# A change to a kernel

A Trainium2 kernel in raw Bass. Each change is traced through the code before it is run; then its result is given, and at the end why.

## The inputs

From the reference program:

~~~python
kernel_name = 'mk_gnn_resnorm_d1_gnn_r32_2a2f4e'
_drawn_inputs = setup_inputs
def setup_inputs(seed: int=0):
    np.random.seed(seed)
    _w = jnp.asarray
    def _rec_inputs():
        import jax
        import jax.numpy as jnp
        _gk = jax.random.key(seed)
        x = -0.000202 + 1 * jax.random.normal(jax.random.fold_in(_gk, 1), (50000, 64), jnp.float32)
        _s = jax.random.randint(jax.random.fold_in(_gk, 2), (25000,), 0, 50000, jnp.int32)
        _d = jax.random.randint(jax.random.fold_in(_gk, 3), (25000,), 0, 50000, jnp.int32)
        _loop = jnp.arange(50000, dtype=jnp.int32)
        src = jnp.concatenate([_s, _d, _loop])
        dst = jnp.concatenate([_d, _s, _loop])
        _o = jnp.argsort(dst, stable=True)
        src = src[_o]
        dst = dst[_o]
        return (x, src, dst)
    x, src, dst = _rec_inputs()
    def _L0_gnn_setup():
        import jax, jax.numpy as jnp
        import numpy as np
        N_NODES = 3125
        N_EDGES = 50000
        D = 64
        def _ngcf_conv(x, W1, W2, src, dst, n_nodes):
            ones = jnp.ones(src.shape[0], dtype=x.dtype)
            deg_out = jnp.clip(jax.ops.segment_sum(ones, src, num_segments=n_nodes), 1.0)
            deg_in = jnp.clip(jax.ops.segment_sum(ones, dst, num_segments=n_nodes), 1.0)
            norm = jax.lax.rsqrt(deg_out[src] * deg_in[dst])
            h_src = x[src]
            h_dst = x[dst]
            msg = (h_src @ W1 + h_src * h_dst @ W2) * norm[:, None]
            agg = jax.ops.segment_sum(msg, dst, num_segments=n_nodes)
            return x @ W1 + agg
        key = jax.random.key(seed)
        ks = jax.random.split(key, 8)
        s = 1.0 / np.sqrt(D)
        return {'x': jax.random.normal(ks[0], (N_NODES, D), dtype=jnp.float32), 'edge_src': jax.random.randint(ks[1], (N_EDGES,), 0, N_NODES, dtype=jnp.int32), 'edge_dst': jax.random.randint(ks[2], (N_EDGES,), 0, N_NODES, dtype=jnp.int32), 'W1_1': jax.random.normal(ks[3], (D, D), dtype=jnp.float32) * s, 'W2_1': jax.random.normal(ks[4], (D, D), dtype=jnp.float32) * s, 'W1_2': jax.random.normal(ks[5], (D, D), dtype=jnp.float32) * s, 'W2_2': jax.random.normal(ks[6], (D, D), dtype=jnp.float32) * s}
    _L0_gnn_all = _L0_gnn_setup()
    _L0_gnn_in = {k: v for k, v in _L0_gnn_all.items() if k in ('W1_1', 'W2_1', 'W1_2', 'W2_2')}
    del _L0_gnn_all
    return {'x': x, 'src': src, 'dst': dst, 'L0_gnn_W1_1': _L0_gnn_in['W1_1'], 'L0_gnn_W2_1': _L0_gnn_in['W2_1'], 'L0_gnn_W1_2': _L0_gnn_in['W1_2'], 'L0_gnn_W2_2': _L0_gnn_in['W2_2']}
def setup_inputs(seed=0):
    import zlib
    import numpy as np
    out = dict(_drawn_inputs(seed))
    spreads = {}
    factors = {}
    for name, (base, spread) in spreads.items():
        noise = np.random.default_rng([zlib.crc32(name.encode()), seed]).standard_normal(out[name].shape)
        drawn = base * np.exp(spread * noise) if base else spread * noise
        out[name] = jnp.asarray(drawn.astype(out[name].dtype))
    for name, factor in factors.items():
        out[name] = (out[name] * factor).astype(out[name].dtype)
    return out
~~~

## The kernel

This version passes the check below. Parts that the changes do not touch are left out, as marked.

~~~python
from contextlib import ExitStack
import numpy as np
import concourse.bass as bass
from concourse import mybir
P = 128
N_NODES, D, N_EDGES = 50000, 64, 100000
EPS = 1e-5
F32 = mybir.dt.float32
I32 = mybir.dt.int32
F16 = mybir.dt.float16
BF16 = mybir.dt.bfloat16
ALU = mybir.AluOpType
ACT = mybir.ActivationFunctionType
AX = mybir.AxisListType
TILES = 392
FULL_TILES = N_NODES // P
LAST_ROWS = N_NODES - FULL_TILES * P
ROW = D + 1
# ... lines 19 to 50 left out
def prepare(nc, x, src, dst, tables, keepers):
    k = keepers
    with ExitStack() as ctx:
        def sb(name, shape, dt=F32):
            return ctx.enter_context(nc.sbuf_tensor("a_" + name, shape, dt))
        def sem(name):
            return ctx.enter_context(nc.semaphore("a_" + name))
# ... lines 58 to 81 left out
        root, square = sb("root", [P, TILES]), sb("square", [P, TILES])
# ... lines 83 to 85 left out
        padded, num_made, dst_in, src_in, w_in = sem("padded"), sem("num_made"), sem("dst_in"), sem("src_in"), sem("w_in")
        built, consts, zero_out = sem("built"), sem("consts"), sem("zero_out")
        made, kept_made, float_made, shifted_made, number_made = (sem(n) for n in ("made", "kept_made", "float_made", "shifted_made", "number_made"))
        base_made, base_up, carry_made, carry_down = sem("base_made"), sem("base_up"), sem("carry_made"), sem("carry_down")
        ints_made, halves_made, turned, copied, rel_made, checked = (sem(n) for n in (
            "ints_made", "halves_made", "turned", "copied", "rel_made", "checked"))
        hots_made, spread_made, piece_placed, added = sem("hots_made"), sem("spread_made"), sem("piece_placed"), sem("added")
        number16_made, differed, deg_made, root_made, norm_step, norm_made = (sem(n) for n in (
            "number16_made", "differed", "deg_made", "root_made", "norm_step", "norm_made"))
        tail_made, table_out = sem("tail_made"), sem("table_out")
        x_in = [sem(f"x_in{i}") for i in range(len(X_LOADS) + 1)]
# ... lines 97 to 108 left out
        def _(sp):
# ... lines 110 to 112 left out
            sp.dma_start(d_i[FULL_RUNS:FULL_RUNS + 1, 0:RUN + 1], dst[FULL_RUNS * RUN:(FULL_RUNS + 1) * RUN + 1].unsqueeze(0)).then_inc(dst_in, 16)
            sp.dma_start(d_i[EP - 1:EP, 0:LAST_RUN], dst[(EP - 1) * RUN:N_EDGES].unsqueeze(0)).then_inc(dst_in, 16)
            def load(i):
                a, b = X_LOADS[i]
                sp.dma_start(k.xh[:, a:b, 0:D], x_full[:, a:b, :]).then_inc(x_in[i], 16)
# ... lines 118 to 121 left out
            sp.dma_start(k.xh[0:LAST_ROWS, FULL_TILES, 0:D], x[FULL_TILES * P:N_NODES, :]).then_inc(x_in[-1], 16)
# ... lines 123 to 129 left out
            for l in range(2):
                sp.dma_start(tables[l][0:1, :], zero[0:1, 0:(ROW, D)[l]]).then_inc(zero_out, 16)
            for n, (a, b) in enumerate(NORM_TILES):
# ... lines 133 to 138 left out
                sp.dma_start(table[:, a * ROW:b * ROW], k.xh[:, a:b, :].rearrange("p t d -> p (t d)")).then_inc(table_out, 16)
# ... lines 140 to 143 left out
        def _(pool):
# ... lines 145 to 166 left out
            G.tensor_scalar(number_h, number, float(LOW), 1.0 / 64, ALU.add, ALU.mult).then_inc(number_made, 1)
# ... lines 168 to 181 left out
        def _(pe):
# ... lines 183 to 190 left out
            nc.tensor.matmul(bank[7][0:EP, 0:1], carry_row[0:1, 0:EP], k.ones[0:1, 0:1], start=True, stop=True).then_inc(carry_down, 1)
# ... lines 192 to 235 left out
        def _(act):
            A = nc.scalar.activation
# ... lines 238 to 240 left out
            act.dma_start(s_i[FULL_RUNS:FULL_RUNS + 1, :], src[FULL_RUNS * RUN:(FULL_RUNS + 1) * RUN].unsqueeze(0)).then_inc(src_in, 16)
            act.dma_start(s_i[EP - 1:EP, 0:LAST_RUN], src[(EP - 1) * RUN:N_EDGES].unsqueeze(0)).then_inc(src_in, 16)
            def copy(a):
                act.wait_ge(turned, a + 1)
                A(COPIES[a][:, :], half(a)[:, 0:RAWS], ACT.Copy).then_inc(copied, 1)
            act.wait_ge(dst_in, 48)
            A(node_f, d_i[:, 0:RUN], ACT.Copy).then_inc(float_made, 1)
            act.wait_ge(ints_made, 1)
            A(lane, lane_i, ACT.Copy).then_inc(halves_made, 1)
            act.wait_ge(ints_made, 2)
            A(col, col_i, ACT.Copy, scale=1.0 / P).then_inc(halves_made, 1)
            copy(0)
            act.wait_ge(ints_made, 3)
            A(stile, stile_i, ACT.Identity, bias=k.ones[0:EP, :]).then_inc(halves_made, 1)
            act.wait_ge(ints_made, 4)
            A(slane, slane_i, ACT.Identity, bias=k.ones[0:EP, :]).then_inc(halves_made, 1)
            copy(2)
            act.wait_ge(ints_made, 5)
            A(low, low_i, ACT.Identity, bias=k.ones[0:EP, :]).then_inc(halves_made, 1)
            for a in range(3, 6):
                copy(a)
            for n, (a, b) in enumerate(NORM_TILES):
                act.wait_ge(added, NORM_FRAMES[n] + 1)
                A(k.number16[:, a + 1:b + 1], node_grid[:, BACK + a:BACK + b], ACT.Copy).then_inc(number16_made, 1)
                act.wait_ge(deg_made, n + 1)
                A(root[:, a:b], k.deg[:, a:b], ACT.Sqrt).then_inc(root_made, 1)
        @block.vector
        def _(dve):
# ... lines 269 to 278 left out
            V.memset(k.xh[:, FULL_TILES:TILES, :], 0.0).then_inc(tail_made, 1)
            V.memset(k.eps[:, :], EPS)
            V.memset(k.tally[:, :], 0.0)
# ... lines 282 to 293 left out
            step(V.scalar_tensor_tensor(ahead, tile_i, float(CAP), kb, ALU.mult, ALU.subtract))
# ... lines 295 to 301 left out
            step(V.scalar_tensor_tensor(drop_i, step_up, 0.0, is_self, ALU.not_equal, ALU.mult))
# ... lines 303 to 312 left out
            def hots(i):
# ... lines 314 to 317 left out
                V.tensor_tensor(hot[i % 3][:, :, 0:nb * w].rearrange("q l (b p) -> q l b p", b=nb), lanes[:, :, 0:w].unsqueeze(2).to_broadcast([P, P, nb, w]),
                                by_raw(lane_t, f, b0, nb).unsqueeze(1).to_broadcast([P, P, nb, w]), ALU.is_equal).then_inc(hots_made, 1)
            def spreads(f):
# ... lines 321 to 323 left out
                rel = by_raw(rel_t, f).unsqueeze(1).to_broadcast(shape)
                if f:
                    dve.wait_ge(spread_made, f)
                V.tensor_tensor(wide(near_s), rel, win_s[:, FRAME_SHIFT[f]:FRAME_SHIFT[f] + WIN, 0:w].unsqueeze(2).to_broadcast(shape), ALU.is_equal)
                step(V.tensor_tensor(wide(near_n), rel, win_n[:, :, 0:w].unsqueeze(2).to_broadcast(shape), ALU.is_equal))
                if f >= 2:
                    dve.wait_ge(piece_placed, LAST_PIECE[f - 2] + 1)
                for a in range(4):
                    last = V.tensor_tensor(wide(spread[f % 2][:, a]), wide((near_s, near_n)[a == 3]), by_raw(value_t[a], f).unsqueeze(1).to_broadcast(shape), ALU.mult)
# ... lines 333 to 345 left out
            def norms(i):
                a, b = NORM_TILES[i]
                r, q, d = root[:, a:b], square[:, a:b], k.deg[:, a:b]
                dve.wait_ge(root_made, i + 1)
                step(V.reciprocal(r, r))
                step(V.tensor_tensor(q, r, r, ALU.mult))
                step(V.tensor_tensor(q, q, d, ALU.mult))
                step(V.tensor_scalar(q, q, -0.5, 1.5, ALU.mult, ALU.add))
                V.tensor_tensor(k.xh[:, a:b, D], r, q, ALU.mult).then_inc(norm_made, 1)
            def row_numbers(a, b):
                step(V.scalar_tensor_tensor(row_f[:, a:b], k.grid[:, 1, BACK + a:BACK + b], float(TILES), k.grid[:, 0, BACK + a:BACK + b], ALU.mult, ALU.add))
# ... lines 357 to 370 left out
            for f in range(1, 6):
# ... lines 372 to 377 left out
                if f - 2 in NORM_FRAMES:
                    norms(NORM_FRAMES.index(f - 2))
# ... lines 380 to 386 left out
            norms(2)
# ... lines 388 to 392 left out
            norms(3)
# ... lines 394 to 398 left out
            norms(4)
            norms(5)
BATCH = [8] * 49 + [4, 2]
FIRST = [sum(BATCH[:b]) for b in range(len(BATCH) + 1)]
BATCHES = len(BATCH)
GROUP = [(t, t + 8) for t in range(0, TILES - 8, 8)] + [(TILES - 8, TILES - 4), (TILES - 4, TILES)]
GROUPS = len(GROUP)
GN = 8
RING = 4
BANKS = 3
COUNTED = [[b for b in range(48) if b % 4 != 3], [b for b in range(48) if b % 4 == 3] + [48, 49, 50]]
COUNT_AT = [{b: b for b in COUNTED[0] if b < 45}, {b: b for b in COUNTED[1] if b < 45}]
for l, late in enumerate(([45, 46], [47, 48, 49, 50])):
# ... lines 412 to 418 stand in the diff
    return max(b for b in range(BATCHES) if FIRST[b] <= chunk)
BEGINS = [CAP * a // P for a, _ in GROUP]
ENDS = [batch_of(min(CHUNKS - 1, (CAP * (b - 1) + REACH - 1) // P)) for _, b in GROUP]
GROUP_OF = [g for g, (a, b) in enumerate(GROUP) for _ in range(a, b)]
def ended(s):
    return [g for g in range(GROUPS) if ENDS[g] == s]
def layer(nc, l, x, out, tables, flag, keepers):
    k = keepers
    with ExitStack() as ctx:
        def sb(name, shape, dt=F32):
            return ctx.enter_context(nc.sbuf_tensor(f"c{l}_" + name, shape, dt))
        def sem(name):
            return ctx.enter_context(nc.semaphore(f"c{l}_" + name))
        def ps(name, shape):
            return ctx.enter_context(nc.psum_tensor(f"c{l}_" + name, shape, F32))
        row = (ROW, D)[l]
        rows = sb("rows", [P, RING, 8, row])
        rest, lo = sb("rest", [P, 2, 8, D]), sb("lo", [P, 2, 8, D], BF16)
        sel = sb("sel", [P, 2, 8, 4 * P], BF16)
# ... lines 438 to 444 stand in the diff
        else:
            res, z, sq = sb("res", [P, 3, GN, D]), sb("z", [P, 4, GN, D]), sb("sq", [P, GN, D])
            total, var, std, rstd = (sb(n, [P, 4, GN]) for n in ("total", "var", "std", "rstd"))
            differs, totals, bad = sb("differs", [P, TILES], F16), sb("totals", [1, 4]), sb("bad", [1, 4])
        p_sum = [ps(f"sum{i}", [P, GN, D]) for i in range(BANKS)]
        p_out = [ps(f"out{i}", [P, GN, D]) for i in range(2)]
        p_turn = [ps(f"turn{i}", [P, 4, P]) for i in range(2)]
        split, sel_made, summed, own_made, scaled_made, sums_made, uv_made, turned, uvt_made, multiplied = (sem(n) for n in (
            "split", "sel_made", "summed", "own_made", "scaled_made", "sums_made", "uv_made", "turned", "uvt_made", "multiplied"))
# ... lines 454 to 469 stand in the diff
        def landed(eng, b):
            eng.wait_ge(gathered[b % RING], 16 * sum(BATCH[b % RING:b + 1:RING]))
        def wide(g):
            return GROUP[g][1] - GROUP[g][0]
        @block.sync
        def _(sp):
# ... lines 476 to 482 stand in the diff
                n = min(b, FULL_TILES) - a
                sp.dma_start(res[:, g % 3, 0:n], x_full[:, a:a + n, :]).then_inc(res_in[g % 3], 16)
                if b > FULL_TILES:
                    sp.dma_start(res[0:LAST_ROWS, g % 3, n], x[FULL_TILES * P:N_NODES, :]).then_inc(res_in[g % 3], 16)
# ... lines 487 to 508 stand in the diff
            for b in range(BATCHES):
                done(pool, (rows_scaled, summed)[l], b - RING + 1)
                for i in range(BATCH[b]):
                    c = FIRST[b] + i
                    nc.gpsimd.indirect_dma_start(out=rows[:, b % RING, i], out_offset=None, in_=tables[l],
                                                 in_offset=bass.IndirectOffsetOnAxis(ap=k.row_i[:, c:c + 1], axis=0)).then_inc(gathered[b % RING], 16)
        @block.tensor
        def _(pe):
            def add_up(b):
                pe.wait_ge(sel_made, b + 1)
                pe.wait_ge(split, b + 1)
                for i in range(BATCH[b]):
                    c = FIRST[b] + i
                    for g in range(GROUPS):
                        if BEGINS[g] == c:
                            done(pe, uv_made, g - BANKS + 1)
                    for n, t in enumerate(band(c)):
                        g = GROUP_OF[t]
                        first = c == BEGINS[g] and t == GROUP[g][0]
                        for q, part in enumerate((top(parts[:, b % part_ring, i]), top(rest[:, b % 2, i]), lo[:, b % 2, i])):
                            last = nc.tensor.matmul(p_sum[g % BANKS][:, t - GROUP[g][0], :], sel[:, b % 2, i, n * P:(n + 1) * P], part,
                                                    start=first and q == 0, stop=q == 2, skip_group_check=True)
                last.then_inc(summed, 1)
            def count(b):
                pe.wait_ge(hots_made, COUNTS[l].index(b) + 1)
                for i in range(BATCH[b]):
                    last = nc.tensor.matmul(k.p_count[:, 0:TILES], hot_l[:, i], hot_t[:, i], start=l == 0 and b == COUNTS[0][0] and i == 0,
                                            stop=l == 1 and b == COUNTS[1][-1] and i == BATCH[b] - 1, skip_group_check=True)
                last.then_inc(counted, 1)
# ... lines 538 to 543 stand in the diff
            def turn(g):
                pe.wait_ge(uv_made, g + 1)
                done(pe, uvt_made, g)
# ... lines 547 to 564 stand in the diff
            def add_own(g):
                a, b = GROUP[g]
                done(act, sums_made, g - 1)
                for t in range(a, b):
                    last = A(own[:, g % 2, t - a, :], k.xh[:, t, 0:D], ACT.Copy, scale=k.xh[:, t, D:ROW])
                last.then_inc(own_made, 1)
            def scale(g):
                a, b = GROUP[g]
                act.wait_ge(sums_made, g + 1)
                for t in range(a, b):
                    last = A(p_sum[g % BANKS][:, t - a, :], p_sum[g % BANKS][:, t - a, :], ACT.Copy, scale=k.xh[:, t, D:ROW])
                last.then_inc(scaled_made, 1)
            def turned_back(g):
                act.wait_ge(turned, g + 1)
                done(act, multiplied, g - 1)
                w = wide(g)
                for h in range(0, w, 4):
                    last = A(uvt[:, g % 2, h:h + 4, :], p_turn[h // 4][:, :, :], ACT.Copy)
                last.then_inc(uvt_made, 1)
            def relu(g):
                a, b = GROUP[g]
# ... lines 586 to 597 stand in the diff
                done(act, var_made, g)
                A(sq[:, 0:wide(g)], z[:, g % 4, 0:wide(g)], ACT.Square).then_inc(squared, 1)
            def deviate(g):
                act.wait_ge(var_made, g + 1)
# ... lines 602 to 631 stand in the diff
            n_steps = [0]
            def step(ins):
                n_steps[0] += 1
                ins.then_inc(step_made, 1)
                dve.wait_ge(step_made, n_steps[0])
            def select(b):
                done(dve, summed, b - 1)
                for i in range(BATCH[b]):
                    c = FIRST[b] + i
                    t, w = band(c)[0], P * len(band(c))
                    a = P * t % LOW
                    last = V.tensor_scalar(sel[:, b % 2, i, 0:w], k.place[:, a:a + w], k.grid[:, 2, BACK + c:BACK + c + 1], None, ALU.is_equal)
                last.then_inc(sel_made, 1)
            def cut(b):
                n, j = BATCH[b], b % 2
                landed(dve, b)
                done(dve, summed, b - 1)
                whole = parts[:, b % part_ring, 0:n]
                if l == 0:
                    V.tensor_tensor(whole, rows[:, b % RING, 0:n, 0:D], rows[:, b % RING, 0:n, D:ROW].to_broadcast([P, n, D]), ALU.mult).then_inc(rows_scaled, 1)
                    dve.wait_ge(rows_scaled, b + 1)
                high = whole.rearrange("p c d -> p (c d)")
                V.tensor_tensor(rest[:, j, 0:n].rearrange("p c d -> p (c d)"), high, top(high), ALU.subtract).then_inc(rest_made, 1)
                dve.wait_ge(rest_made, b + 1)
                low = rest[:, j, 0:n].rearrange("p c d -> p (c d)")
                V.tensor_tensor(lo[:, j, 0:n].rearrange("p c d -> p (c d)"), low, top(low), ALU.subtract).then_inc(split, 1)
            def hots(b):
                i = COUNTS[l].index(b)
                n, c = BATCH[b], FIRST[b]
                done(dve, counted, i)
# ... lines 662 to 666 left out
            def join(g):
                w, bank = wide(g), p_sum[g % BANKS]
                dve.wait_ge(own_made, g + 1)
                dve.wait_ge(summed, ENDS[g] + 1)
                V.tensor_tensor(bank[:, 0:w], bank[:, 0:w], own[:, g % 2, 0:w], ALU.add).then_inc(sums_made, 1)
            def norms(g):
                a, b = GROUP[g]
                return k.xh[:, a:b, D:ROW].to_broadcast([P, b - a, D])
            def scale(g):
                bank = p_sum[g % BANKS][:, 0:wide(g)]
                dve.wait_ge(sums_made, g + 1)
                V.tensor_tensor(bank, bank, norms(g), ALU.mult).then_inc(scaled_made, 1)
            def scaled_rows(g):
# ... lines 680 to 693 stand in the diff
                h = k.xh[:, a:b, 0:D]
                dve.wait_ge(scaled_made, g + 1)
                done(dve, turned, g - 1)
                V.tensor_tensor(uv[:, j, 0:w, 0, :], bank[:, 0:w], h, ALU.add)
                V.tensor_tensor(uv[:, j, 0:w, 1, :], bank[:, 0:w], h, ALU.mult).then_inc(uv_made, 1)
            def centre(g):
                w, j, r = wide(g), g % 4, g % 3
                dve.wait_ge(multiplied, g + 1)
                dve.wait_ge(res_in[r], 16 * (g // 3 + 1) + 16 * (g == GROUPS - 1))
                done(dve, y_made, g - 3)
                V.tensor_tensor(z[:, j, 0:w], res[:, r, 0:w], p_out[g % 2][:, 0:w], ALU.add).then_inc(z_made, 1)
                dve.wait_ge(z_made, g + 1)
                V.tensor_reduce(total[:, j, 0:w], z[:, j, 0:w], AX.X, ALU.add).then_inc(total_made, 1)
                dve.wait_ge(total_made, g + 1)
                V.scalar_tensor_tensor(z[:, j, 0:w], total[:, j, 0:w].unsqueeze(2).to_broadcast([P, w, D]), -1.0 / D, z[:, j, 0:w],
                                       ALU.mult, ALU.add).then_inc(centred, 1)
            def vary(g):
                w, j = wide(g), g % 4
                dve.wait_ge(squared, g + 1)
                V.tensor_reduce(var[:, j, 0:w], sq[:, 0:w], AX.X, ALU.add).then_inc(var_made, 1)
            def deviate(g):
                dve.wait_ge(std_made, g + 1)
                V.reciprocal(rstd[:, g % 4], std[:, g % 4]).then_inc(rstd_made, 1)
            def check():
# ... lines 718 to 721 left out
                V.tensor_reduce(k.tally[:, 0:1], checks[:, :], AX.X, ALU.add)
                V.tensor_reduce(k.tally[:, 1:2], filled[:, :], AX.X, ALU.add)
                V.tensor_reduce(k.tally[:, 2:3], here[:, :], AX.X, ALU.add)
            def verdict():
                dve.wait_ge(counted, len(COUNTS[1]))
                V.memset(differs[:, FULL_TILES:TILES], 0.0)
                step(V.scalar_tensor_tensor(differs[:, 0:FULL_TILES], k.p_count[:, 0:FULL_TILES], 1.0, k.deg[:, 0:FULL_TILES], ALU.add, ALU.not_equal))
                last = slice(FULL_TILES, FULL_TILES + 1)
                step(V.scalar_tensor_tensor(differs[0:LAST_ROWS, last], k.p_count[0:LAST_ROWS, last], 1.0, k.deg[0:LAST_ROWS, last], ALU.add, ALU.not_equal))
                V.tensor_reduce(k.tally[:, 3:4], differs[:, :], AX.X, ALU.add).then_inc(tally_made, 1)
            def verdict_end():
                dve.wait_ge(tallied, 1)
                step(V.tensor_copy(totals[:, :], k.p_count[0:1, 400:404]))
                for c, want in enumerate((0, N_EDGES - N_NODES, N_NODES, 0)):
                    last = V.tensor_scalar(bad[:, c:c + 1], totals[:, c:c + 1], float(want), None, ALU.not_equal)
                step(last)
                step(V.tensor_reduce(totals[:, 0:1], bad[:, :], AX.X, ALU.add))
                V.tensor_copy(flag[:, :], totals[:, 0:1])
            if l == 0:
                check()
            else:
                V.memset(std[:, :, :], 1.0)
                V.memset(var[:, :, :], 1.0)
# ... lines 745 to 779 stand in the diff
G_GROUP = 8
G_GROUPS = G_TILES // G_GROUP
assert G_CHUNKS * GP == N_EDGES and G_GROUPS * G_GROUP * GP == N_NODES
G_DRAM = {"g_table": (N_NODES, D), "g_hidden": (N_NODES, D), "g_sums": (N_NODES + GP, D),
          "g_deg0": (N_NODES + GP, 1), "g_deg1": (N_NODES + GP, 1)}
def general_path(nc, x, src, dst, weights, out, dram, run_if):
    with ExitStack() as ctx:
        def sb(name, shape, dt=F32):
            return ctx.enter_context(nc.sbuf_tensor("g_" + name, shape, dt))
        def sem(name):
            return ctx.enter_context(nc.semaphore("g_" + name))
        ident, before = sb("ident", [GP, GP]), sb("before", [GP, GP])
        spare_i, spare = sb("spare_i", [GP, 1], I32), sb("spare", [GP, 1])
        ones, zero, eps = sb("ones", [GP, 1]), sb("zero", [GP, G_GROUP * D]), sb("eps", [GP, 1])
# ... lines 794 to 803 left out
        mean, var, std, rstd = (sb(n, [GP, G_GROUP]) for n in ("mean", "var", "std", "rstd"))
# ... lines 805 to 808 left out
        p_out = ctx.enter_context(nc.psum_tensor("g_p_out", [GP, 512], F32))
        made, consts, cleared, w_in = sem("made"), sem("consts"), sem("cleared"), sem("w_in")
        key_in, key_spread, key_turned, same_made = sem("key_in"), sem("key_spread"), sem("key_turned"), sem("same_made")
        gathered, summed, total_made, added = sem("gathered"), sem("summed"), sem("total_made"), sem("added")
        deg_in, deg_made, rooted = sem("deg_in"), sem("deg_made"), sem("rooted")
        group_in, sums_in, uv_made, turned, uvt_made = sem("group_in"), sem("sums_in"), sem("uv_made"), sem("turned"), sem("uvt_made")
        multiplied, act_made, centred, squared = sem("multiplied"), sem("act_made"), sem("centred"), sem("squared")
        var_made, std_made, group_made, group_out = sem("var_made"), sem("std_made"), sem("group_made"), sem("group_out")
        hidden_out = sem("hidden_out")
# ... lines 818 to 821 left out
        sv = dram["g_sums"][0:N_NODES, :].rearrange(by_lane, p=GP)
        PASSES = [(src, dram["g_deg0"], False), (dst, dram["g_deg1"], False),
                  (dst, dram["g_sums"], True), (dst, dram["g_sums"], True)]
        @block.sync
        def _(sp):
            with run_if(sp):
# ... lines 828 to 830 left out
                def keys(n):
                    with sp.Fori(0, G_CHUNKS) as c:
                        sp.dma_start(key_i[:, :], PASSES[n][0][bass.ds(c * GP, GP)].unsqueeze(1)).then_inc(key_in, 16)
                        sp.dma_start(from_i[:, :], src[bass.ds(c * GP, GP)].unsqueeze(1)).then_inc(key_in, 16)
# ... lines 835 to 840 left out
                for k in range(2):
                    sp.dma_start(deg[:, k, :], dram[f"g_deg{k}"][0:N_NODES, :].rearrange("(p t) one -> p (t one)", p=GP)).then_inc(deg_in, 16)
# ... lines 843 to 848 left out
                for l in range(2):
                    keys(2 + l)
                    sp.wait_ge(added, 16 * (3 + l) * G_CHUNKS)
                    done = G_GROUPS * (1 + l)
                    with sp.Fori(0, G_GROUPS) as g:
# ... lines 854 to 856 left out
                        sp.wait_ge(group_made, g + (1 + done))
# ... lines 858 to 862 left out
                        sp.wait_ge(group_out, 16 * g + 16 * (1 + done))
                        sp.nop(nofuse=True)
        @block.gpsimd
        def _(pool):
            with run_if(pool):
# ... lines 868 to 870 left out
                nc.gpsimd.iota(spare_i[:, :], pattern=[[1, 1]], base=N_NODES, channel_multiplier=1).then_inc(consts, 1)
# ... lines 872 to 880 left out
                for k in range(2):
                    pool.dma_start(dram[f"g_deg{k}"][0:N_NODES, :].rearrange("(p t) one -> p (t one)", p=GP),
                                   zero[:, 0:G_TILES]).then_inc(cleared, 16)
                    pool.dma_start(dram[f"g_deg{k}"][N_NODES:, :], zero[:, 0:1]).then_inc(cleared, 16)
                clear_sums()
                pool.dma_start(dram["g_sums"][N_NODES:, :], zero[:, 0:D]).then_inc(cleared, 16)
                pool.wait_ge(cleared, 16 * (5 + G_GROUPS))
                for n, (_, into, gather) in enumerate(PASSES):
                    done = n * G_CHUNKS
# ... lines 890 to 893 left out
                    with pool.Fori(0, G_CHUNKS) as c:
                        if gather:
                            pool.wait_ge(key_in, 32 * c + 32 * (1 + done))
# ... lines 897 to 900 left out
                        pool.wait_ge(total_made, c + (1 + done))
# ... lines 902 to 904 left out
                        pool.wait_ge(added, 16 * c + 16 * (1 + done))
                        pool.nop(nofuse=True)
        @block.tensor
        def _(pe):
            with run_if(pe):
                pe.wait_ge(consts, 6)
                pe.wait_ge(w_in, 64)
                def edges(n):
                    done, gather = n * G_CHUNKS, PASSES[n][2]
                    with pe.Fori(0, G_CHUNKS) as c:
                        pe.wait_ge(key_spread, c + (1 + done))
                        nc.tensor.matmul(p_row[:, 0:GP], key_b[:, :], ident[:, :], start=True, stop=True).then_inc(key_turned, 1)
                        pe.wait_ge(same_made, c + (1 + done))
# ... lines 918 to 920 left out
                        else:
                            nc.tensor.matmul(p_sum[:, 0:1], same[:, :], ones[:, :], start=True, stop=True).then_inc(summed, 1)
# ... lines 923 to 937 left out
        def _(act):
            with run_if(act):
                act.wait_ge(deg_made, 1)
                nc.scalar.activation(root[:, :, :], deg[:, :, :], ACT.Sqrt).then_inc(rooted, 1)
                for l in range(2):
                    with act.Fori(0, G_GROUPS) as g:
                        act.wait_ge(turned, g + (1 + l * G_GROUPS))
                        nc.scalar.activation(uvt[:, 0:4, :], p_turn[0][:, 0:4 * GP].rearrange("p (t n) -> p t n", n=GP), ACT.Copy)
                        nc.scalar.activation(uvt[:, 4:8, :], p_turn[1][:, 0:4 * GP].rearrange("p (t n) -> p t n", n=GP),
                                             ACT.Copy).then_inc(uvt_made, 1)
                        if l == 1:
# ... lines 949 to 951 left out
                            nc.scalar.activation(std[:, :], var[:, :], ACT.Sqrt, bias=eps[:, :], scale=1.0 / D).then_inc(std_made, 1)
        @block.vector
        def _(dve):
            with run_if(dve):
# ... lines 956 to 969 left out
                def edges(n):
                    done, gather = n * G_CHUNKS, PASSES[n][2]
                    K = 8
                    with dve.Fori(0, G_CHUNKS) as c:
                        step, k = stepper(count[0], K, c)
                        dve.wait_ge(key_in, 32 * c + 32 * (1 + done))
                        step(V.tensor_copy(key[:, :], key_i[:, :]))
                        V.tensor_copy(key_b[:, :], key[:, :].to_broadcast([GP, GP])).then_inc(key_spread, 1)
                        step(V.tensor_tensor(shifted[:, :], key[:, :], spare[:, :], ALU.subtract))
                        dve.wait_ge(key_turned, c + (1 + done))
                        step(V.tensor_scalar(same[:, :], p_row[:, 0:GP], key[:, :], None, ALU.is_equal))
                        V.tensor_copy(total[:, 0:1], ones[:, :]).then_inc(same_made, 1)
# ... lines 982 to 986 left out
                        dve.wait_ge(summed, c + (1 + done))
# ... lines 988 to 1006 left out
                with dve.Fori(0, G_GROUPS) as g:
                    dve.wait_ge(group_in, 16 * g + 16)
                    V.tensor_tensor(yg[:, :, :], xg[:, :, :], spread(0, g), ALU.mult).then_inc(group_made, 1)
                for l in range(2):
                    edges(2 + l)
                    K = 3 if l == 0 else 7
                    with dve.Fori(0, G_GROUPS) as g:
# ... lines 1014 to 1021 left out
                        if l == 0:
                            step(V.tensor_scalar(zg[:, :, :], product, 0.0, None, ALU.max))
                            V.tensor_tensor(yg[:, :, :], zg[:, :, :], spread(0, g), ALU.mult).then_inc(group_made, 1)
                        else:
# ... lines 1026 to 1035 left out
                            V.tensor_tensor(yg[:, :, :], zg[:, :, :], across(rstd), ALU.mult).then_inc(group_made, 1)
# ... lines 1037 to 1041 left out
        k.ident, k.ones, k.eps = (keep(n, [P, w], F32, ctx) for n, w in (("ident", P), ("ones", 1), ("eps", 1)))
# ... lines 1043 to 1048 left out
        k.extreme, k.tally = keep("extreme", [P, 2], F32, ctx), keep("tally", [P, 4], F32, ctx)
        k.xh = keep("xh", [P, TILES, ROW], F32, ctx)
INPUTS = ["x", "src", "dst", "L0_gnn_W1_1", "L0_gnn_W2_1", "L0_gnn_W1_2", "L0_gnn_W2_2"]
def build(nc, x, src, dst, weights, out, dram):
    tables = [dram["table0"], dram["table1"]]
    with ExitStack() as last:
        def keep(name, shape, dt=F32, stack=last):
            return stack.enter_context(nc.sbuf_tensor("k_" + name, shape, dt))
        flag = keep("flag", [1, 1], I32)
        with ExitStack() as ctx:
            k = Kept(keep, ctx, weights)
            prepare(nc, x, src, dst, tables, k)
            k.p_count = ctx.enter_context(nc.psum_tensor("k_p_count", [P, 512], F32))
# ... lines 1062 to 1081 left out
~~~

## The check

Each version is built for the chip and then run in the instruction-level simulator with its race detector on. The run must end, and the outputs must be finite and agree with the reference within bounds. A version can fail by a data race, a semaphore race, a deadlock, NaN or inf, wrong values, a read of memory that it has not written, or a refusal by the build. The simulator fills memory that was never written with NaN and refuses most reads of bytes that still belong to an earlier tile.

## Change 1, to the kernel above

~~~diff
--- before.py
+++ after.py
@@ -412,7 +412,9 @@
     for i, b in enumerate(late):
         COUNT_AT[l][3 + 8 * i if l == 0 else 5 + 8 * i] = b
 COUNTS = [[COUNT_AT[l][s] for s in sorted(COUNT_AT[l])] for l in range(2)]
-END_GROUPS = (GROUPS - 2, GROUPS - 1)
+END_GROUPS = (GROUPS - 3, GROUPS - 2, GROUPS - 1)
+VERDICT = 46
+assert max(COUNT_AT[1]) < VERDICT
 assert sorted(COUNTS[0] + COUNTS[1]) == list(range(BATCHES))
 assert FIRST[-1] == CHUNKS
 def batch_of(chunk):
@@ -438,7 +440,7 @@
         hot_l, hot_t = sb("hot_l", [P, 8, P], F16), sb("hot_t", [P, 8, TILES], F16)
         own = sb("own", [P, 2, GN, D])
         uv, uvt = sb("uv", [P, 2, GN, 2, D]), sb("uvt", [P, 2, GN, P])
-        y = sb("y", [P, 2, GN, D])
+        y = sb("y", [P, 4, GN, D])
         if l == 0:
             yr = sb("yr", [P, 2, 8, D])
             filled, here, checks = sb("filled", [P, CHUNKS]), sb("here", [P, TILES]), sb("checks", [P, 2])
@@ -454,16 +456,20 @@
         rows_scaled, rest_made, y_made, step_made = (sem(n) for n in ("rows_scaled", "rest_made", "y_made", "step_made"))
         z_made, total_made, centred, squared, var_made, std_made, rstd_made = (sem(n) for n in (
             "z_made", "total_made", "centred", "squared", "var_made", "std_made", "rstd_made"))
+        hidden_made = sem("hidden_made")
         hots_made, counted, cleared = sem("hots_made"), sem("counted"), sem("cleared")
         tally_made, tallied = sem("tally_made"), sem("tallied")
         gathered = [sem(f"gathered{j}") for j in range(RING)]
-        stored, res_in = [sem(f"stored{j}") for j in range(2)], [sem(f"res_in{j}") for j in range(3)]
+        stored, res_in = [sem(f"stored{j}") for j in range(4)], [sem(f"res_in{j}") for j in range(3)]
         block = ctx.enter_context(nc.Block())
         x_full = x[0:FULL_TILES * P, :].rearrange("(t p) d -> p t d", p=P)
         out_full = out[0:FULL_TILES * P, :].rearrange("(t p) d -> p t d", p=P)
         parts = yr if l == 0 else rows
         part_ring = (2, RING)[l]
-        STEPS = range(BATCHES + 6)
+        STEPS = range(BATCHES - 2)
+        b1, b2 = BATCHES - 2, BATCHES - 1
+        g0, g1, g2, g3 = range(GROUPS - 4, GROUPS)
+        assert ended(b1 - 2) == [g0] and ended(b1 - 1) == [g1] and ended(b1) == [] and ended(b2) == [g2, g3]
         def done(eng, s, v):
             if v > 0:
                 eng.wait_ge(s, v)
@@ -476,7 +482,7 @@
             if l == 1:
                 sp.wait_ge(cleared, 1)
             table1 = tables[1][1:1 + P * TILES, :].rearrange("(p t) d -> p t d", p=P)
-            stores = [0, 0]
+            stores = [0] * 4
             def fetch(g):
                 a, b = GROUP[g]
                 done(sp, z_made, g - 2)
@@ -487,22 +493,29 @@
             def store(g):
                 a, b = GROUP[g]
                 sp.wait_ge(y_made, g + 1)
-                stores[g % 2] += 1
+                stores[g % 4] += 1
                 if l == 0:
-                    sp.dma_start(table1[:, a:b, :], y[:, g % 2, 0:b - a]).then_inc(stored[g % 2], 16)
+                    sp.dma_start(table1[:, a:b, :], y[:, g % 4, 0:b - a]).then_inc(stored[g % 4], 16)
                     return
                 n = min(b, FULL_TILES) - a
-                sp.dma_start(out_full[:, a:a + n, :], y[:, g % 2, 0:n]).then_inc(stored[g % 2], 16)
+                sp.dma_start(out_full[:, a:a + n, :], y[:, g % 4, 0:n]).then_inc(stored[g % 4], 16)
                 if b > FULL_TILES:
-                    stores[g % 2] += 1
-                    sp.dma_start(out[FULL_TILES * P:N_NODES, :], y[0:LAST_ROWS, g % 2, n]).then_inc(stored[g % 2], 16)
+                    stores[g % 4] += 1
+                    sp.dma_start(out[FULL_TILES * P:N_NODES, :], y[0:LAST_ROWS, g % 4, n]).then_inc(stored[g % 4], 16)
             for s in STEPS:
                 if l == 1:
                     for g in ended(s):
                         fetch(g)
-                for g in ended(s - 2 - 3 * l):
+                for g in ended(s - 2 - 2 * l):
                     store(g)
-            for j in range(2):
+            if l == 1:
+                fetch(g2)
+                store(g0 - 2)
+                fetch(g3)
+                store(g0 - 1)
+            for g in (g0, g1, g2, g3):
+                store(g)
+            for j in range(4):
                 sp.wait_ge(stored[j], 16 * stores[j])
         @block.gpsimd
         def _(pool):
@@ -538,6 +551,8 @@
             def multiply(g):
                 pe.wait_ge(uvt_made, g + 1)
                 done(pe, (y_made, z_made)[l], g - 1)
+                if l == 0 and g - 2 in END_GROUPS:
+                    pe.wait_ge(hidden_made, 1)
                 for n in range(wide(g)):
                     last = nc.tensor.matmul(p_out[g % 2][:, n, :], uvt[:, g % 2, n, :], k.wcat[:, l, :], start=True, stop=True)
                 last.then_inc(multiplied, 1)
@@ -547,18 +562,28 @@
                 for n in range(wide(g)):
                     last = nc.tensor.transpose(p_turn[n // 4][:, n % 4, :], uv[:, g % 2, n].rearrange("p a d -> p (a d)"), k.ident[:, :])
                 last.then_inc(turned, 1)
+            def tally():
+                pe.wait_ge(tally_made, 1)
+                nc.tensor.matmul(k.p_count[0:1, 400:404], k.ones[:, :], k.tally[:, :], start=True, stop=True).then_inc(tallied, 1)
             for s in STEPS:
                 for g in ended(s - 2):
                     multiply(g)
-                if s < BATCHES:
-                    add_up(s)
+                add_up(s)
                 for g in ended(s - 1):
                     turn(g)
                 if s in COUNT_AT[l]:
                     count(COUNT_AT[l][s])
-            if l == 1:
-                pe.wait_ge(tally_made, 1)
-                nc.tensor.matmul(k.p_count[0:1, 400:404], k.ones[:, :], k.tally[:, :], start=True, stop=True).then_inc(tallied, 1)
+                if l == 1 and s == VERDICT + 1:
+                    tally()
+            multiply(g0)
+            add_up(b1)
+            add_up(b2)
+            turn(g1)
+            multiply(g1)
+            turn(g2)
+            turn(g3)
+            multiply(g2)
+            multiply(g3)
         @block.scalar
         def _(act):
             A = nc.scalar.activation
@@ -586,12 +611,12 @@
                 act.wait_ge(multiplied, g + 1)
                 if g in END_GROUPS:
                     act.wait_ge(y_made, g + 1)
+                    A(k.xh[:, a:b, 0:D], p_out[g % 2][:, 0:b - a, :], ACT.Relu).then_inc(hidden_made, 1)
+                    return
                 A(k.xh[:, a:b, 0:D], p_out[g % 2][:, 0:b - a, :], ACT.Relu)
-                if g in END_GROUPS:
-                    return
-                done(act, stored[g % 2], 16 * (g // 2))
+                done(act, stored[g % 4], 16 * (g // 4))
                 for t in range(a, b):
-                    last = A(y[:, g % 2, t - a, :], p_out[g % 2][:, t - a, :], ACT.Relu, scale=k.xh[:, t, D:ROW])
+                    last = A(y[:, g % 4, t - a, :], p_out[g % 2][:, t - a, :], ACT.Relu, scale=k.xh[:, t, D:ROW])
                 last.then_inc(y_made, 1)
             def square(g):
                 act.wait_ge(centred, g + 1)
@@ -602,30 +627,55 @@
                 A(std[:, g % 4], var[:, g % 4], ACT.Sqrt, bias=k.eps[:, :], scale=1.0 / D).then_inc(std_made, 1)
             def normalize(g):
                 act.wait_ge(rstd_made, g + 1)
-                done(act, stored[g % 2], 16 * (g // 2))
+                done(act, stored[g % 4], 16 * (g // 4))
                 for n in range(wide(g)):
-                    last = A(y[:, g % 2, n, :], z[:, g % 4, n, :], ACT.Copy, scale=rstd[:, g % 4, n:n + 1])
+                    last = A(y[:, g % 4, n, :], z[:, g % 4, n, :], ACT.Copy, scale=rstd[:, g % 4, n:n + 1])
                 last.then_inc(y_made, 1)
             for s in STEPS:
                 if l == 1:
+                    for g in ended(s - 3):
+                        square(g)
                     for g in ended(s - 4):
-                        square(g)
-                    for g in ended(s - 5):
                         deviate(g)
                 for g in ended(s - 1):
-                    if g not in END_GROUPS:
-                        scale(g)
+                    scale(g)
+                for g in ended(s):
+                    add_own(g)
                 if l == 0:
                     for g in ended(s - 2):
                         relu(g)
-                for g in ended(s):
-                    add_own(g)
-                if l == 1:
-                    for g in ended(s - 5):
-                        if g not in END_GROUPS:
-                            normalize(g)
+                else:
+                    for g in ended(s - 4):
+                        normalize(g)
                 for g in ended(s - 1):
                     turned_back(g)
+            add_own(g2)
+            if l == 0:
+                relu(g0)
+                add_own(g3)
+                for g in (g1, g2, g3):
+                    turned_back(g)
+                for g in (g1, g2, g3):
+                    relu(g)
+            else:
+                square(g0 - 1)
+                deviate(g0 - 2)
+                add_own(g3)
+                normalize(g0 - 2)
+                turned_back(g1)
+                deviate(g0 - 1)
+                square(g0)
+                normalize(g0 - 1)
+                turned_back(g2)
+                turned_back(g3)
+                deviate(g0)
+                square(g1)
+                normalize(g0)
+                deviate(g1)
+                square(g2)
+                square(g3)
+                deviate(g2)
+                deviate(g3)
         @block.vector
         def _(dve):
             V = nc.vector
@@ -680,14 +730,14 @@
                 w = wide(g)
                 dve.wait_ge(multiplied, g + 1)
                 dve.wait_ge(y_made, g)
-                done(dve, stored[g % 2], 16 * (g // 2))
-                V.scalar_tensor_tensor(y[:, g % 2, 0:w], p_out[g % 2][:, 0:w], 0.0, norms(g), ALU.max, ALU.mult).then_inc(y_made, 1)
+                done(dve, stored[g % 4], 16 * (g // 4))
+                V.scalar_tensor_tensor(y[:, g % 4, 0:w], p_out[g % 2][:, 0:w], 0.0, norms(g), ALU.max, ALU.mult).then_inc(y_made, 1)
             def normalize(g):
                 w, j = wide(g), g % 4
                 dve.wait_ge(rstd_made, g + 1)
                 dve.wait_ge(y_made, g)
-                done(dve, stored[g % 2], 16 * (g // 2))
-                V.tensor_tensor(y[:, g % 2, 0:w], z[:, j, 0:w], rstd[:, j, 0:w].unsqueeze(2).to_broadcast([P, w, D]), ALU.mult).then_inc(y_made, 1)
+                done(dve, stored[g % 4], 16 * (g // 4))
+                V.tensor_tensor(y[:, g % 4, 0:w], z[:, j, 0:w], rstd[:, j, 0:w].unsqueeze(2).to_broadcast([P, w, D]), ALU.mult).then_inc(y_made, 1)
             def products(g):
                 a, b = GROUP[g]
                 w, j, bank = b - a, g % 2, p_sum[g % BANKS]
@@ -745,35 +795,59 @@
                 V.memset(res[:, :, :, :], 0.0).then_inc(cleared, 1)
             select(0)
             for s in STEPS:
-                if s < BATCHES:
-                    cut(s)
+                cut(s)
                 for g in ended(s - 1):
                     join(g)
-                    if g in END_GROUPS:
-                        scale(g)
-                if s + 1 < BATCHES:
-                    select(s + 1)
+                select(s + 1)
                 if l == 1:
-                    for g in ended(s - 5):
+                    for g in ended(s - 4):
                         deviate(g)
-                        if g in END_GROUPS:
-                            normalize(g)
                 for g in ended(s - 1):
                     products(g)
                 if s in COUNT_AT[l]:
                     hots(COUNT_AT[l][s])
-                if l == 0:
+                if l == 1:
+                    for g in ended(s - 3):
+                        vary(g)
                     for g in ended(s - 2):
-                        if g in END_GROUPS:
-                            scaled_rows(g)
-                else:
-                    for g in ended(s - 3):
                         centre(g)
-                    for g in ended(s - 4):
-                        vary(g)
+                    if s == VERDICT:
+                        verdict()
+                    if s == VERDICT + 2:
+                        verdict_end()
+            cut(b1)
+            join(g1)
+            scale(g1)
+            select(b2)
+            cut(b2)
+            products(g1)
             if l == 1:
-                verdict()
-                verdict_end()
+                deviate(g0 - 2)
+                vary(g0 - 1)
+                centre(g0)
+            for g in (g2, g3):
+                join(g)
+                scale(g)
+            for g in (g2, g3):
+                products(g)
+            if l == 0:
+                for g in (g1, g2, g3):
+                    scaled_rows(g)
+            else:
+                deviate(g0 - 1)
+                vary(g0)
+                centre(g1)
+                deviate(g0)
+                vary(g1)
+                centre(g2)
+                centre(g3)
+                deviate(g1)
+                normalize(g1)
+                for g in (g2, g3):
+                    vary(g)
+                for g in (g2, g3):
+                    deviate(g)
+                    normalize(g)
 GP = 125
 G_CHUNKS = N_EDGES // GP
 G_TILES = N_NODES // GP
~~~

### Trace

1. Hunks in order.
 - Constants: END_GROUPS grows to three; VERDICT = 46 and an assert are added.
 - `y` goes from 2 to 4 slots (+4096 B per partition).
 - `hidden_made` is new, `stored` has four semaphores, STEPS is `range(BATCHES - 2)`, and b1, b2, g0..g3 arrive with an assert.
 - SP: slots by `g % 4`, stores one step earlier in layer 1, unrolled tail.
 - PE: an extra wait in `multiply`, `tally` moved to step 47, unrolled tail.
 - ACT: `relu` increments hidden_made for END_GROUPS; square, deviate and normalize come one step earlier; unrolled tail.
 - DVE: same shifts, `verdict` at 46, `verdict_end` at 48, unrolled tail.

2. Numbers. BATCH has 51 entries, so b1=49, b2=50 and STEPS is 0..48. GROUP has 48+2=50 entries, so g0..g3 = 46..49 and END_GROUPS = 47, 48, 49. CAP and REACH are left out. The new assert fixes ended(47)=[46], ended(48)=[47], ended(49)=[] and ended(50)=[48,49]. `sel` holds 4 tiles per chunk, and CAP 130 with REACH near 384 fits both facts. Then ENDS[g] is g+1 up to 47, BEGINS[48]=390 and BEGINS[49]=394. Below, group g ends at step g+1.

3. Space. Layer 1's printed tensors come to about 85 KB and `xh` is 392*65*4=101920 B. Other keepers are left out, so the total cannot be formed. PSUM is unchanged: 3+2+2+1 banks.

4. Is every group and batch handled once?
 - DVE: loop cuts 0..48 and selects 0..49; tail has cut 49, select 50, cut 50. Joins reach 46 in the loop, then 47, 48, 49.
 - ACT: own reaches 47, then 48, 49. ACT scale reaches 46; DVE scales 47..49.
 - PE: turn to 46, then 47..49; multiply to 45, then 46..49.
 - Layer 1: fetch to 47, then 48, 49; store to 43, then 44..49; square to 44, then 45..49; ACT deviate to 43, then 44..49; normalize on ACT to 43, then 44..46, and on DVE 47..49; vary to 44, then 45..49; centre to 45, then 46..49.
 - Layer 0: relu to 45 in the loop, then 46..49; stores to 45, then 46..49. None is missing or doubled.

5. Slots of `y`. `done(act, stored[g % 4], 16 * (g // 4))`: for g=4 this is 16, store(0). For g=43 it is 160, the ten stores 3..39. For g=47 it is 176, store(43) included. For g=49 it is 192, stores 1..45. SP's final waits use `stores[j]`, including the extra partial store of group 49. Each later group's store on a slot is gated by y_made, whose producer waited for the earlier group's store, so the increments of different groups cannot mix.

6. Can `p_out` be overwritten before the late relu in layer 0? `multiply(49)` writes p_out[1], read for 47 by DVE `scaled_rows` and ACT `relu`. It waits y_made>=48 (DVE) and hidden_made>=1. relu(47) is the first to increment that. multiply(48) follows group 46, whose ACT relu does both reads and raises y_made to 47, the value awaited. ACT relu(47) waits y_made>=48, so ACT and DVE do not meet in the bank. This closes on `pe.wait_ge(hidden_made, 1)`.

7. Does layer 0's tail cycle? PE multiply46 needs uvt_made 47 from the loop. add_up49 needs uv_made>=47 for chunk 394, and products(46) is in the loop at s=48. add_up50 needs cut50, which needs summed>=49. turn47 needs products47, which needs only turned>=46. turned_back47 lets multiply47 run; turn48 and turn49 need uv_made 49, 50 and uvt_made 48, 49. products49 waits turned>=48, given by turn47. turned_back49 waits multiplied>=48, given by multiply47 ahead of turn48. Then multiply48 (y_made>=47), scaled_rows47, relu47, multiply49. No cycle.

8. Layer 1's loop at s=48. ACT square44 needs centred 45 and var_made 44, both from DVE s=47. ACT deviate43 needs vary43, same step. DVE deviate43 then needs only that, and sits before products46, which needs ACT scale46, after join46. normalize43 needs rstd_made 44. vary44 needs square44; centre45 needs PE multiply45, y_made>=42 and fetch45. All run forward.

9. Layer 1's tail.
 - ACT: own48, square45, deviate44, own49 (sums_made>=48, DVE join47), normalize44 (DVE deviate44, after products47), turned_back47 (PE turn47).
 - DVE: vary45, centre46 (PE multiply46), join48 and join49 (summed 51, own_made 50), products 48 and 49, deviate45. That needs ACT deviate45 after turned_back47, needing only uv_made 48.
 - DVE vary46 and centre47 need square46 and multiply47. deviate46 follows ACT normalize45 and turned_back 48, 49.
 - centre48 needs multiply48 and fetch48 (z_made>=46). centre49 needs multiply49 (z_made>=48), y_made>=46 from normalize45, and fetch49 (z_made>=47), which SP issues after store44 (y_made 45).
 - ACT deviate47 follows normalize46; DVE normalize47 waits y_made>=47. vary48 lets square49 pass (var_made>=49), vary49 follows, and ACT deviate48, 49 serve DVE deviate48, 49. It ends.

10. Ring hazards. `z` slot 0 at centre48 held group 44: y_made>=45. `rstd` slot at deviate48: same wait. `std` at ACT deviate48: DVE deviate44 was seen through rstd_made>=45 in normalize44. `var` at vary48: ACT deviate44 was seen through std_made>=45. `sq`: `done(act, var_made, g)`. `own` slot 1 at 49: sums_made>=48. `res` slot 0 at 48: z_made>=46 covers centre45.

11. Mixed incrementers. scaled_made passes from ACT (47) to DVE: products(46) on DVE waited for 47 before scale(47). y_made passes likewise by `dve.wait_ge(y_made, g)`. Both are ordered.

12. p_count. COUNT_AT[1] keys are below 46 by assert. verdict at 46 waits for all counts. Its PSUM reads are stepped before tally_made. PE tally at 47 waits for it, and its start=True only clears written bits in the bank, by the Trainium skill's PSUM page, so finished counts stay. verdict_end at 48 waits tallied. PE at 47 waits only on DVE step 46, whose centre43 needs PE step 46. No cycle and no bank meeting.

13. p_sum. join47 and scale47 use bank index 2 while add_up 49 and 50 write 0 and 1; ENDS[47]=48 closes group 47. Bank index 1 is reopened for 49 only after uv_made>=47.

14. Moved order in layer 0, add_own before relu: they touch xh of different groups, and relu(g) waits multiplied, long after own(g) was read.

15. Weighing: no fault is met. The riskiest new access is multiply(49) on p_out[1] in layer 0, closed by the hidden_made wait together with y_made>=48. Remaining doubt rests on left-out keeper sizes and the ENDS assert. The forecast is a pass.

Verdict before the run: it passes the check (chance of passing: 88 in 100).

### Result

The version passed the check. It also gave the right result on a Trainium2 chip.

## Why change 1 passed

A near version failed with a semaphore race:

~~~text
SemaphoreRace: Activation (I-9053) waits for semaphore $177 c0_stored0 >= 16, which can be met by SP (I-1409) (incremented it to 16) and also by SP (I-1413) (incremented it to 32): on hardware the wait may pass after either.
~~~

From that version to this one (the hunks that bear on the fault; one other is left out):

~~~diff
--- before.py
+++ after.py
@@ -461,5 +461,5 @@
         tally_made, tallied = sem("tally_made"), sem("tallied")
         gathered = [sem(f"gathered{j}") for j in range(RING)]
-        stored, res_in = [sem(f"stored{j}") for j in range(2)], [sem(f"res_in{j}") for j in range(3)]
+        stored, res_in = [sem(f"stored{j}") for j in range(4)], [sem(f"res_in{j}") for j in range(3)]
         block = ctx.enter_context(nc.Block())
         x_full = x[0:FULL_TILES * P, :].rearrange("(t p) d -> p t d", p=P)
@@ -483,5 +483,5 @@
                 sp.wait_ge(cleared, 1)
             table1 = tables[1][1:1 + P * TILES, :].rearrange("(p t) d -> p t d", p=P)
-            stores = [0, 0]
+            stores = [0] * 4
             def fetch(g):
                 a, b = GROUP[g]
@@ -494,13 +494,13 @@
                 a, b = GROUP[g]
                 sp.wait_ge(y_made, g + 1)
-                stores[g % 2] += 1
+                stores[g % 4] += 1
                 if l == 0:
-                    sp.dma_start(table1[:, a:b, :], y[:, g % 4, 0:b - a]).then_inc(stored[g % 2], 16)
+                    sp.dma_start(table1[:, a:b, :], y[:, g % 4, 0:b - a]).then_inc(stored[g % 4], 16)
                     return
                 n = min(b, FULL_TILES) - a
-                sp.dma_start(out_full[:, a:a + n, :], y[:, g % 4, 0:n]).then_inc(stored[g % 2], 16)
+                sp.dma_start(out_full[:, a:a + n, :], y[:, g % 4, 0:n]).then_inc(stored[g % 4], 16)
                 if b > FULL_TILES:
-                    stores[g % 2] += 1
-                    sp.dma_start(out[FULL_TILES * P:N_NODES, :], y[0:LAST_ROWS, g % 4, n]).then_inc(stored[g % 2], 16)
+                    stores[g % 4] += 1
+                    sp.dma_start(out[FULL_TILES * P:N_NODES, :], y[0:LAST_ROWS, g % 4, n]).then_inc(stored[g % 4], 16)
             for s in STEPS:
                 if l == 1:
@@ -615,5 +615,5 @@
                     return
                 A(k.xh[:, a:b, 0:D], p_out[g % 2][:, 0:b - a, :], ACT.Relu)
-                done(act, stored[g % 2], 16 * (g // 2 - 1))
+                done(act, stored[g % 4], 16 * (g // 4))
                 for t in range(a, b):
                     last = A(y[:, g % 4, t - a, :], p_out[g % 2][:, t - a, :], ACT.Relu, scale=k.xh[:, t, D:ROW])
@@ -628,5 +628,5 @@
             def normalize(g):
                 act.wait_ge(rstd_made, g + 1)
-                done(act, stored[g % 2], 16 * (g // 2 - 1))
+                done(act, stored[g % 4], 16 * (g // 4))
                 for n in range(wide(g)):
                     last = A(y[:, g % 4, n, :], z[:, g % 4, n, :], ACT.Copy, scale=rstd[:, g % 4, n:n + 1])
@@ -731,5 +731,5 @@
                 dve.wait_ge(multiplied, g + 1)
                 dve.wait_ge(y_made, g)
-                done(dve, stored[g % 2], 16 * (g // 2 - 1))
+                done(dve, stored[g % 4], 16 * (g // 4))
                 V.scalar_tensor_tensor(y[:, g % 4, 0:w], p_out[g % 2][:, 0:w], 0.0, norms(g), ALU.max, ALU.mult).then_inc(y_made, 1)
             def normalize(g):
@@ -737,5 +737,5 @@
                 dve.wait_ge(rstd_made, g + 1)
                 dve.wait_ge(y_made, g)
-                done(dve, stored[g % 2], 16 * (g // 2 - 1))
+                done(dve, stored[g % 4], 16 * (g // 4))
                 V.tensor_tensor(y[:, g % 4, 0:w], z[:, j, 0:w], rstd[:, j, 0:w].unsqueeze(2).to_broadcast([P, w, D]), ALU.mult).then_inc(y_made, 1)
             def products(g):
~~~

The easiest place to break is reuse of a `y` slot. `relu(4)` waits `stored[0] >= 16` by `done(act, stored[g % 4], 16 * (g // 4))`. Only `store(0)` can supply that count. The next increment of `stored[0]` is `store(4)`, held by `sp.wait_ge(y_made, g + 1)` at 5, a count that `relu(4)` itself raises after its wait. The same holds for every later slot turn.

The near version kept four `y` slots but two semaphores, `stored[g % 2]`, and waited `16 * (g // 2 - 1)`. For g=4 that is also 16, yet `store(2)` increments the same semaphore and needs only y_made 3. So stores 0 and 2 can be in flight together. The message shows this on `c0_stored0`: 16 by I-1409, 32 by I-1413. These are likely `store(0)` and `store(2)`, and I-9053 is likely `relu(4)`.

The rule is in the message and the Trainium skill's DMA page: with two DMAs in flight on one semaphore, early engine increments of the later one can fill the count before the first has landed. The kernel before the change was safe with two semaphores because it had two slots and waited `16 * (g // 2)`, so `store(2)` could not start before `relu(2)` had passed its wait for `store(0)`.

The trace in hindsight. Step 5 decided it. It gives the 16 for g=4 and the `y_made` gate that keeps increments apart.

Three false details and one ambiguous one, none harmful:
- Step 7, "needs only turned>=46": `products(47)` also waits scaled_made>=48.
- Step 8, "needs vary43, same step", is true only if it means the s=47 just named: DVE runs `vary(43)` at s=47, ACT `deviate(43)` at s=48.
- Step 9, "needing only uv_made 48": `turned_back(47)` also waits multiplied>=46, and `turn(47)` waits uvt_made>=47.
- Step 12, "PE at 47 waits only on DVE step 46": that holds for `tally()` alone; `add_up(47)` and `turn(45)` in the same PE step wait for `cut(47)` and `products(45)` of DVE step 47.

Step 2's CAP and REACH were guesses beside left-out lines, and step 3 could form no total. The pass settles that the build accepts the space and that the `ENDS` assert holds. It does not give the values of CAP and REACH.

To carry over. When a change deepens a buffer ring written out by DMA, check that every increment of a wait's semaphore that the wait does not count is ordered after the wait or after the increments that it counts. Here that took one semaphore per slot, with the next store on it gated by the work that follows the wait.
